# A change to a kernel

A Trainium2 kernel in raw Bass. Each change is traced through the code before it is run; then its result is given, and at the end why.

## The inputs

From the reference program:

~~~python
kernel_name = 'mk_seq_preln_d1_jaxref_r8_7ce3b1'
~~~

The reference program's inputs, by name, type and shape:

~~~text
L0_attn_x: float32 [4, 1024, 128]
L0_attn_Wqkv: float32 [128, 384]
L0_attn_Wout: float32 [128, 128]
L0_ffn_group_centroids: float32 [8, 128]
L0_ffn_expert_centroids: float32 [32, 128]
L0_ffn_bias: float32 [32]
L0_ffn_wg: float32 [32, 128, 256]
L0_ffn_wu: float32 [32, 128, 256]
L0_ffn_wd: float32 [32, 256, 128]
L0_ffn_sg: float32 [128, 256]
L0_ffn_su: float32 [128, 256]
L0_ffn_sd: float32 [256, 128]
~~~

## The kernel

This version passes the check below. Parts that the changes do not touch are left out, as marked.

~~~python
from collections import namedtuple
from contextlib import ExitStack
import concourse.bass as bass
from concourse import mybir
F32 = mybir.dt.float32
F32R = mybir.dt.float32r
BF16 = mybir.dt.bfloat16
U32 = mybir.dt.uint32
ALU = mybir.AluOpType
ACT = mybir.ActivationFunctionType
AX = mybir.AxisListType
P = 128
H, DH, WIN = 16, 8, 64
HALF = DH // 2
STRIP = 64
NS = P // STRIP
NG = H // NS
# ... lines 18 to 21 left out
PW = 2 * P
NX = 4
NU = PW // P * H // 4
NEG = -1e30
NE, NGR, TOPG, TOPK = 32, 8, 4, 4
# ... lines 27 to 32 left out
def constants(N, T):
    import numpy as np
    cap = max(1, int(N / NE * TOPK * 1.25))
# ... lines 36 to 42 left out
    for s in range(NS):
        for part in range(2):
            head_rows[STRIP * s + part * NG:STRIP * s + (part + 1) * NG] = np.eye(NG)
    fields = {
        "ident": np.eye(P),
        "before": (p[:, None] < p[None, :]),
        "maskq": np.where((kb > p[:, None] % WIN) & (kb <= p[:, None] % WIN + WIN), 0.0, NEG),
        "eye2": (kb % WIN == p[:, None] % WIN),
        "head_rows": head_rows,
        "zero": np.zeros((P, 1)),
        "pen": np.where(p % STRIP == PEN_ROW, NEG, 0.0)[:, None],
        "numbers": np.tile(np.arange(NE), (P, 1)),
        "first": np.tile(np.arange(NE) * (cap // P), (P, 1)),
        "limit": np.tile((np.arange(NE) + 1) * cap, (P, 1)),
        "pair": ((p[:, None, None] * (N // P) + np.arange(N // P)[None, :, None]) * TOPK + np.arange(TOPK)).reshape(P, -1),
# ... lines 58 to 60 left out
    at, where = 0, {}
# ... lines 62 to 64 left out
    return np.concatenate([np.asarray(a, np.float32) for a in fields.values()], 1), where, cap
def block_kernel(nc, x, w_qkv, w_out, group_c, expert_c, bias, w_g, w_u, w_d, s_g, s_u, s_d, const, out, where, cap):
    BT, T, D = x.shape
    N = BT * T
    NT = N // P
    NP = N // PW
    NSLOT = NE * cap
    ST = cap // P
    ROW = D + 2
    OOB = float(1 << 20)
    QK_SCALE = float(DH) ** -0.5
    CH = cap // 2
    TAB = where["cos"][0]
    SHARED_EARLY = 2
# ... lines 79 to 86 stand in the diff
    slots_d = nc.dram_tensor("expert_slots", [NSLOT, ROW], F32, kind="Internal").ap()
    pairs_d = nc.dram_tensor("pair_results", [N * TOPK, D], F32, kind="Internal").ap()
    q_d = nc.dram_tensor("rotated_queries", [NP, NPART, DH, NS, NG * PW], BF16, kind="Internal").ap()
    k_d = nc.dram_tensor("rotated_keys", [NP, NPART, DH, NS, NG * (WIN + PW)], BF16, kind="Internal").ap()
    slots_v = slots_d.rearrange("(e p j) c -> e p (j c)", p=P, j=ST)
    pairs_v = pairs_d.rearrange("(p t k) d -> t p (k d)", p=P, k=TOPK)
    with ExitStack() as ctx:
        def sb(name, shape, dt=F32, stack=None):
            return (stack or ctx).enter_context(nc.sbuf_tensor(name, shape, dt))
        def sem(name):
            return ctx.enter_context(nc.semaphore(name))
        bank_pairs = [ctx.enter_context(nc.psum_tensor(f"banks{i}", [P, 2, 512], F32)) for i in range(4)]
        bank = [bank_pairs[i // 2][:, i % 2] for i in range(8)]
        x_all = sb("x_all", [P, NT, D])
        xT_all = sb("xT_all", [P, WIN + N])
        xfT_all = xT_all[:, WIN:WIN + N]
# ... lines 103 to 109 left out
        wqkv = sb("wqkv", [P, 3 * D])
        wp = sb("wp", [P, 2, D])
        wsw = sb("wsw", [P, 2, D])
        wout = sb("wout", [P, D])
# ... lines 114 to 119 left out
        mT = sb("mT", [P, PW], BF16)
        cent = sb("cent", [NGR + NE, D])
        cent_sq = sb("cent_sq", [NGR + NE, D])
# ... lines 123 to 135 left out
        xn = sb("xn", [P, 2, D])
        ta = sb("ta", [P, 2, PW])
        tb = sb("tb", [P, 2, PW])
        rr = sb("rr", [P, 2, PW])
        r1 = sb("r1", [P, 2, PW])
        parts = sb("parts", [P, 2, 3, 2, WIN + PW], BF16)
        tabs = sb("tabs", [P, 2, T])
        mx = sb("mx", [P, 2, NS, NG])
        mp = sb("mp", [P, 2, NS, STRIP], BF16)
        pvT = sb("pvT", [P, 2, 512])
        rec = sb("rec", [P, 2, H])
        on = sb("on", [P, 2, D])
        oT = sb("oT", [P, PW])
        xfe = sb("xfe", [P, NB, 2, TOPK, ROW])
        sc = sb("sc", [P, 2, NGR + NE])
        es = sb("es", [P, 2, NE])
# ... lines 152 to 159 left out
        ed4 = sb("ed4", [P, 2, TOPK])
        ex4 = sb("ex4", [P, 2, TOPK])
        exs = sb("exs", [P, 2])
        exr = sb("exr", [P, 2])
        oh = sb("oh", [P, 2, TOPK, NE])
# ... lines 165 to 167 left out
        ohp = sb("ohp", [P, 2, TOPK, NE])
        sidx = sb("sidx", [P, NB, 2, TOPK], U32)
        sgw = sb("sgw", [P, FF])
        suw = sb("suw", [P, FF])
        sdw = sb("sdw", [P, 2, D])
        wgu = sb("wgu", [P, 2, 2, FF])
        wdn = sb("wdn", [P, 2, 2, D])
        fill = sb("fill", [P, ST, ROW])
        zero = sb("zero", [P, TOPK * D])
        xg = sb("xg", [P, 2, ST, ROW])
        ypair = sb("ypair", [P, 2, ST, 2])
        yidx = sb("yidx", [P, 2, ST], U32)
        with ExitStack() as attention_only:
            qS = sb("qS", [P, NX, NG, PW], BF16, attention_only)
            kS = sb("kS", [P, NX, NG, WIN + PW], BF16, attention_only)
            pt = sb("pt", [P, NU, 512], F32, attention_only)
            vals = sb("vals", [P, 2, 2, 2, H, 32], F32, attention_only)
        wgu_parts = sb("wgu_parts", [P, 2, 2, 2, FF], F32R)
        xgT_parts = sb("xgT_parts", [P, 2, 2, cap], F32R)
        hact = sb("hact", [P, 2, 2, cap])
        sact = sb("sact", [P, 2, 2, 512])
        yout = sb("yout", [P, 2, ST, D])
        rload = sb("rload", [P, NR, TOPK, D])
        results = [rload[:, 2 * c:2 * c + 2] for c in range(NR // 2)]
        names = """const_loaded tab_loaded x_first x_loaded wqkv_loaded attn_w_loaded w_loaded cent_loaded fill_done zero_done
        filled zeroed cent_sum cent_len cent_unit centT_done centT_evac casts pick_cast fills swapped strip_fill strip_pen key_lead
        ln1 n_pow xn_ready xnT_done xnT_evac proj_done rope_c rope_s rope_sum split_hi split_rest split_mid split_lo
        qk_written v_done v_evac v_prev vals_zero p1_scores p1_reduced negm mT_done mT_evac
        p2_scores exp_done pv_done pv_evac pvT_done recip onorm oT_done oT_evac wout_done x1_ready ln2 w_pow xf_ready xf_copied
        xfT_done xfT_evac router_done sc_ready route gate_exp gate_done sel_ready acc_ready pos_done
        pos_read slots slot_ready sh_gu sh_act sh_mul sh_down sh_added
        xgT_done xgT_hi xgT_lo wgu_hi wgu_lo gu_done h_act h_mul down_done y_evac ypair_ready yidx_ready half_sum comb_step stored""".split()
        S = namedtuple("Semaphores", names)(*[sem(n) for n in names])
        strips = [sem(f"strips{b}") for b in range(NX)]
        dispatched = [sem(f"dispatched{b}") for b in range(NB)]
        wgu_arrived = [sem(f"wgu_arrived{b}") for b in range(2)]
        wdn_arrived = [sem(f"wdn_arrived{b}") for b in range(2)]
        xg_arrived = [sem(f"xg_arrived{b}") for b in range(2)]
        y_sent = [sem(f"y_sent{b}") for b in range(2)]
        r_arrived = [sem(f"r_arrived{b}") for b in range(NR // 2)]
        def wait(eng, s, value):
            if not (isinstance(value, int) and value < 1):
                eng.wait_ge(s, value)
# ... lines 211 to 234 left out
        def _(sp):
            sp.dma_start(x_all[:, 0:4, :], x_v[:, 0:4, :]).then_inc(S.x_first, 16)
            sp.dma_start(cst[:, :], const[:, 0:TAB]).then_inc(S.const_loaded, 16)
            sp.dma_start(tabs[:, :, :], const[:, TAB:TAB + 2 * T].rearrange("p (w t) -> p w t", w=2))\
              .then_inc(S.tab_loaded, 16)
            sp.wait_ge(S.wqkv_loaded, 16)
            sp.dma_start(x_all[:, 4:NT, :], x_v[:, 4:NT, :]).then_inc(S.x_loaded, 16)
            def load_wgu(e, c):
                sp.dma_start(wgu[:, c, 0], w_g[e]).then_inc(wgu_arrived[c], 16)
                sp.dma_start(wgu[:, c, 1], w_u[e]).then_inc(wgu_arrived[c], 16)
            def load_wdn(e, c):
# ... lines 246 to 257 stand in the diff
                        sp.wait_ge(S.key_lead, m + 1)
                    rows = to[m, first:first + step * (count - 1) + 1:step].rearrange("n d s (g t) -> (d s g) n t", g=NG)
# ... lines 260 to 266 stand in the diff
                write_part(m, 0)
                sp.wait_ge(S.split_mid, m + 1)
                write_part(m, 1)
                sp.wait_ge(S.split_lo, m + 1)
                write_part(m, 2)
                wait(sp, S.p2_scores, NU * (m - NX + 1))
                sp.wait_ge(S.qk_written, 16 * 6 * (m + 1))
                for strip, given in ((qS, q_d), (kS, k_d)):
# ... lines 275 to 286 stand in the diff
                    sp.dma_start(sdw[:, :, :], s_d.rearrange("(c p) n -> p c n", c=2)).then_inc(S.w_loaded, 16)
# ... lines 288 to 293 stand in the diff
                load_slots(e, e)
            def reload(e, c):
                sp.wait_ge(S.xgT_done, 2 * (e - 1))
                sp.wait_ge(S.ypair_ready, e - 1)
                load_slots(e, c)
                sp.wait_ge(S.wgu_lo, e - 1)
                load_wgu(e, c)
            def reload_down(e, c):
                sp.wait_ge(S.down_done, e - 1)
                load_wdn(e, c)
            reload(2, 0)
            with sp.Fori(0, (NE - 4) // 2) as i:
# ... lines 306 to 311 left out
            for b in range(2):
                sp.wait_ge(y_sent[b], 16 * ST * (NE // 2))
            sp.wait_ge(S.zeroed, 16 * NZERO)
            pairs_in = pairs_d.rearrange("(p t k) d -> p t (k d)", p=P, k=TOPK)
            def load_results(q):
                c = q % (NR // 2)
                sp.dma_start(results[c].rearrange("p t k d -> p (t k d)"),
# ... lines 319 to 321 left out
            for q in range(NR // 2, NT // 2):
                sp.wait_ge(S.comb_step, CSTEPS * (q - NR // 2 + 1))
                load_results(q)
        @block.gpsimd
        def _(pool):
            g = nc.gpsimd
            g.memset(mhalf[:, :], -0.5).then_inc(S.cent_len, 1)
            g.memset(fill[:, :, 0:D], 0.0).then_inc(S.fill_done, 1)
            g.memset(fill[:, :, D:D + 1], OOB).then_inc(S.fill_done, 1)
            g.memset(fill[:, :, D + 1:ROW], 0.0).then_inc(S.fill_done, 1)
            g.memset(qS[:, :, :, :].rearrange("p x g t -> p (x g t)").bitcast(F32), 1.0019378662109375).then_inc(S.strip_fill, 1)
            g.memset(zero[:, :], 0.0).then_inc(S.zero_done, 1)
            g.memset(xT_all[:, 0:WIN], 0.0).then_inc(S.fills, 1)
            g.memset(mp[:, :, :, :], 0.0).then_inc(S.fills, 1)
            def step(n, f, p, s, w, r, z):
# ... lines 337 to 342 left out
                def paced(maxima_done):
                    if p is not None:
                        pool.wait_ge(S.p1_reduced, NU * p + maxima_done)
                        hold(pool)
                def first_power():
                    pool.wait_ge(S.ln1, 5 * n + 5)
                    if n == 0:
                        pool.wait_ge(S.cent_len, 1)
# ... lines 351 to 353 left out
                if n == 0:
                    pool.wait_ge(S.cent_sum, 1)
                    g.tensor_scalar(cent_n[:, 1:2], cent_n[:, 0:1], 1e-24, None, ALU.max).then_inc(S.cent_len, 1)
                    pool.wait_ge(S.cent_len, 2)
                    g.tensor_tensor(cent_n[:, 2:3], cent_n[:, 1:2], mhalf[0:NGR + NE, 0:1], ALU.pow)\
                     .then_inc(S.cent_len, 1)
                    pool.wait_ge(S.vals_zero, 1)
                    g.memset(vals[:, :, :, :, :, DH:DH + 1], 1.0).then_inc(S.fills, 1)
# ... lines 362 to 369 left out
                    dispatch(y, 1, 2)
                    if f is not None:
                        pool.wait_ge(S.rope_sum, f + 1)
                        hold(pool)
                    dispatch(y, 1, 3)
# ... lines 375 to 382 stand in the diff
                    pool.wait_ge(S.slot_ready, z + 1)
                    hold(pool)
                    paced(6)
                    dispatch(z, 0, 0)
                    if w is not None:
# ... lines 388 to 396 left out
                    if p is None:
                        for k in range(TOPK):
# ... lines 399 to 404 left out
            pool.wait_ge(S.zeroed, 16 * NZERO)
            def scatter(e, c, more):
                pool.wait_ge(S.yidx_ready, e + 1)
                for j in range(ST):
                    if j == 3 and more:
                        pool.wait_ge(S.h_mul, 4 * e + 8)
                    pool.wait_ge(S.y_evac, ST * e + (j + 1))
                    hold(pool)
                    g.indirect_dma_start(
                        out=pairs_d, out_offset=bass.IndirectOffsetOnAxis(ap=yidx[:, c, j:j + 1], axis=0),
                        in_=yout[:, c, j, :], in_offset=None, bounds_check=N * TOPK - 1,
# ... lines 416 to 422 left out
        def _(act):
# ... lines 424 to 428 left out
            act.dma_start(bias_b[:, :], bias.rearrange("(o e) -> o e", o=1).broadcast_to([P, NE]))\
               .then_inc(S.attn_w_loaded, 16)
            act.wait_ge(S.cent_loaded, 32)
            a.activation(cent_sq[:, :], cent[:, :], ACT.Square, accum_out=cent_n[:, 0:1]).then_inc(S.cent_sum, 1)
            act.wait_ge(S.const_loaded, 16)
            a.copy(vals[:, :, :, :, :, :].rearrange("p x j b h c -> p (x j b h c)"),
                   field("zero").broadcast_to([P, 2 * 2 * 2 * H * 32])).then_inc(S.vals_zero, 1)
            def step(n, f, p, s, w, r, z):
                def exponentials(j, c):
                    if s is not None:
                        wait(act, S.pv_done, 2 * (s - 1) + (j + 1))
                        for st in range(NS):
# ... lines 441 to 455 stand in the diff
                exponentials(0, 0)
                if z is not None:
                    act.wait_ge(S.route, 16 * z + 15)
                    wait(act, S.gate_done, 2 * z)
                    for j in range(2):
                        a.activation(ex4[:, j], ed4[:, j], ACT.Exp, accum_out=exs[:, j:j + 1]).then_inc(S.gate_exp, 1)
                exponentials(0, 1)
                if w is not None:
                    act.wait_ge(S.oT_done, w + 1)
                    a.copy(oT[:, :], bank[7][:, 0:PW]).then_inc(S.oT_evac, 1)
                if f is not None:
                    lead = parts[:, f % 2, :, 1, 0:WIN]
                    wait(act, S.qk_written, 16 * 6 * (f - 1))
                    if f % NX:
                        act.wait_ge(S.split_lo, f)
                        a.copy(lead, parts[:, 1 - f % 2, :, 1, PW:]).then_inc(S.key_lead, 1)
                    else:
                        a.copy(lead, field("zero").unsqueeze(2).broadcast_to([P, 3, WIN])).then_inc(S.key_lead, 1)
                    act.wait_ge(S.rope_sum, f + 1)
                    wait(act, S.qk_written, 16 * 6 * (f - 1))
                    a.copy(parts[:, f % 2, 0, :, WIN:], rr[:, :, :]).then_inc(S.split_hi, 1)
                if s is None:
                    middle()
                if r is not None:
                    act.wait_ge(S.xf_ready, 2 * r + 2)
                    for j in range(2):
                        a.copy(xfe[:, r % NB, j, 1:TOPK, 0:D],
                               xfe[:, r % NB, j, 0:1, 0:D].broadcast_to([P, TOPK - 1, D])).then_inc(S.xf_copied, 1)
# ... lines 484 to 490 stand in the diff
                exponentials(1, 0)
                if p is not None:
                    act.wait_ge(S.v_done, p + 1)
                    if p == 0:
                        act.wait_ge(S.vals_zero, 1)
                        act.wait_ge(S.fills, 3)
                    wait(act, S.pv_done, 2 * (p - 1))
                    new = bank[4][:, 0:PW].rearrange("p (j h d) -> p j h d", j=2, h=H)
                    b = p % 2
                    a.copy(vals[:, b, :, 1, :, 0:DH], new).then_inc(S.v_evac, 1)
                    a.copy(vals[WIN:P, b, :, 0, :, 0:DH], new[0:WIN]).then_inc(S.v_evac, 1)
                    a.copy(vals[0:WIN, b, 1, 0, :, 0:DH], new[WIN:P, 0]).then_inc(S.v_evac, 1)
                    if p:
                        act.wait_ge(S.v_evac, 3 * p)
                        a.copy(vals[0:WIN, b, 0, 0, :, 0:DH], vals[WIN:P, 1 - b, 1, 1, :, 0:DH]).then_inc(S.v_prev, 1)
                if s is not None:
                    middle()
# ... lines 508 to 514 stand in the diff
                    a.copy(mT[:, :], bank[7][:, :].bitcast(BF16)[:, 0:PW]).then_inc(S.mT_evac, 1)
            attention_steps(step)
            def shared_step(m, _):
                if m is not None:
                    for h in range(2):
                        act.wait_ge(S.sh_gu, 4 * m.n + (2 * h + 1))
# ... lines 521 to 523 left out
            def expert_step(en, e, ed):
# ... lines 525 to 536 left out
                if ed is not None:
                    act.wait_ge(S.down_done, ed.n + 1)
                    wait(act, y_sent[ed.b], 16 * ST * ed.half)
                    act.wait_ge(S.ypair_ready, ed.n + 1)
                    hold(act)
                    for j in range(ST):
                        a.activation(yout[:, ed.b, j], bank[6 + j // 4][:, j % 4 * D:(j % 4 + 1) * D], ACT.Copy,
# ... lines 544 to 548 left out
            with act.Fori(0, NT // 2) as i:
                act.wait_ge(S.comb_step, CSTEPS * (i + 1))
                act.dma_start(out_v[:, bass.ds(2 * i, 2), :], x_all[:, bass.ds(2 * i, 2), :]).then_inc(S.stored, 16)
            act.wait_ge(S.stored, 16 * NT // 2)
        @block.tensor
        def _(pe):
# ... lines 555 to 557 left out
            def step(n, f, p, s, w, r, z):
                def first_scores(j, c):
                    u = NU * p + 4 * j + NS * c
                    if u == 0:
                        pe.wait_ge(S.casts, 6)
                        pe.wait_ge(S.centT_evac, 1)
                        pe.wait_ge(S.strip_fill, 2)
                        pe.wait_ge(S.strip_pen, 1)
                    if u == NU * p:
                        pe.wait_ge(strips[p % NX], 16 * 2 * NS * (p // NX + 1))
                    wait(pe, S.p1_reduced, u)
                    for st in range(NS):
                        rows = slice(STRIP * st, STRIP * (st + 1))
                        for hb in range(2):
                            mm(bank[st][hb * WIN:(hb + 1) * WIN, :].rearrange("p (c j) -> p c j", c=4),
                               ident_b[rows, rows], maskq_b[rows, :].unsqueeze(1).broadcast_to([STRIP, 4, P]),
                               start=True, stop=False, skip_group_check=True)
                    for i in range(4):
                        for st in range(NS):
                            rows = slice(STRIP * st, STRIP * (st + 1))
                            for hb in range(2):
                                at = j * P + hb * WIN
                                last = mm(bank[st][hb * WIN:(hb + 1) * WIN, i * P:(i + 1) * P],
                                          qS[rows, p % NX, 4 * c + i, at:at + WIN],
                                          kS[rows, p % NX, 4 * c + i, at:at + P],
                                          start=False, stop=(i == 3), skip_group_check=True)
                            if i == 3:
                                last.then_inc(S.p1_scores, 1)
                def second_scores(j, c):
                    u = NU * s + 4 * j + NS * c
                    if u == 0:
                        pe.wait_ge(S.pick_cast, 1)
                        pe.wait_ge(S.fills, 3)
                        pe.wait_ge(S.attn_w_loaded, 16 * 2)
                    if u == NU * s:
                        pe.wait_ge(S.mT_evac, s + 1)
                    wait(pe, S.exp_done, u)
                    for st in range(NS):
                        rows = slice(STRIP * st, STRIP * (st + 1))
                        mm(bank[2 + st][:, :].rearrange("p (c j) -> p c j", c=4), maskq_b[rows, :],
                           eye2_b[rows, :].unsqueeze(1).broadcast_to([STRIP, 4, P]),
                           start=True, stop=False, skip_group_check=True)
                    for i in range(4):
                        for st in range(NS):
                            rows = slice(STRIP * st, STRIP * (st + 1))
                            mm(bank[2 + st][:, i * P:(i + 1) * P], pick[rows, 4 * c + i, :], mT[rows, j * P:(j + 1) * P],
                               start=False, stop=False, skip_group_check=True)
                    for i in range(4):
                        for hb in range(2):
                            for st in range(NS):
                                rows = slice(STRIP * st, STRIP * (st + 1))
                                at = j * P + hb * WIN
                                last = mm(bank[2 + st][:, i * P + hb * WIN:i * P + (hb + 1) * WIN],
                                          kS[rows, s % NX, 4 * c + i, at:at + P],
                                          qS[rows, s % NX, 4 * c + i, at:at + WIN], start=False,
# ... lines 613 to 623 stand in the diff
                                for st in range(NS):
                                    h = NS * (4 * c + ii) + st
# ... lines 626 to 632 stand in the diff
                def norm_turned():
                    pe.wait_ge(S.xn_ready, 2 * f + 2)
                    if z is not None:
                        pe.wait_ge(S.sc_ready, z + 1)
                    wait(pe, S.rope_s, f)
                    for j in range(2):
                        last = nc.tensor.transpose(bank[5][:, j * P:(j + 1) * P], xn[:, j], ident)
                    last.then_inc(S.xnT_done, 1)
                def projection_swapped():
                    pe.wait_ge(S.xnT_evac, f + 1)
                    if f == 0:
                        pe.wait_ge(S.swapped, 6)
                    for c in range(2):
                        last = mm(bank[5][:, c * PW:(c + 1) * PW], wsw[:, c], xT_all[:, WIN + f * PW:WIN + (f + 1) * PW],
                                  start=True, stop=True)
                    last.then_inc(S.proj_done, 1)
                def projection():
# ... lines 650 to 654 left out
                    for c in range(2):
                        last = mm(bank[4][:, c * PW:(c + 1) * PW], wp[:, c], xT_all[:, WIN + f * PW:WIN + (f + 1) * PW],
                                  start=True, stop=True)
                    last.then_inc(S.proj_done, 1)
                    if f == 0:
                        pe.wait_ge(S.cent_unit, 1)
                        nc.tensor.transpose(bank[0][:, 0:NGR + NE], cent_sq[:, :], ident[0:NGR + NE, 0:NGR + NE])\
                          .then_inc(S.centT_done, 1)
                if f is not None and s is None:
                    norm_turned()
                    projection_swapped()
                    projection()
# ... lines 667 to 672 stand in the diff
                    for j in range(2):
                        for q in range(4):
# ... lines 675 to 684 stand in the diff
                    pe.wait_ge(S.v_evac, 3 * min(z + 4, NP))
                    both = bank[4][:, 0:2 * NE].rearrange("p (j e) -> p j e", j=2)
                    m = marks[:, z % 2]
                    mm(both, before_b[:, :], m[:, 1:3], start=True, stop=False, skip_group_check=True)
                    mm(both, ones_b[:, :], m[:, 0:1].broadcast_to([P, 2, NE]), start=False, stop=False,
# ... lines 690 to 698 left out
                if s is not None:
                    second_scores(0, 1)
                if w is not None:
                    pe.wait_ge(S.onorm, w + 1)
                    for j in range(2):
                        last = nc.tensor.transpose(bank[7][:, j * P:(j + 1) * P], on[:, j], ident)
                    last.then_inc(S.oT_done, 1)
                if p is not None:
                    first_scores(1, 0)
# ... lines 708 to 715 stand in the diff
                        last = mm(bank[7][:, PW + j * D:PW + (j + 1) * D], oT[:, j * P:(j + 1) * P], wout[:, :],
                                  start=True, stop=True)
                    last.then_inc(S.wout_done, 1)
                if r is not None:
                    pe.wait_ge(S.xf_ready, 2 * r + 2)
# ... lines 721 to 724 left out
                    for j in range(2):
                        last = nc.tensor.transpose(bank[5][:, j * P:(j + 1) * P], xfe[:, r % NB, j, 0, 0:D], ident)
                    last.then_inc(S.xfT_done, 1)
                if s is not None:
                    second_scores(1, 0)
                if p is not None:
# ... lines 731 to 735 left out
                    for j in range(2):
                        at = WIN + p * PW + j * P
                        last = mm(bank[4][:, j * D:(j + 1) * D], xT_all[:, at:at + P], wqkv[:, 2 * D:3 * D],
                                  start=True, stop=True)
                    last.then_inc(S.v_done, 1)
                if p is not None:
                    first_scores(1, 1)
                if r is not None:
                    pe.wait_ge(S.xfT_evac, r + 1)
                    for j in range(2):
                        at = PW + j * (NGR + NE)
                        last = mm(bank[5][:, at:at + NGR + NE], xfT_all[:, r * PW + j * P:r * PW + (j + 1) * P],
                                  centT[:, :], start=True, stop=True)
# ... lines 749 to 756 stand in the diff
                        pe.wait_ge(S.x1_ready, w + 1)
                    for j in range(2):
                        last = nc.tensor.transpose(bank[7][:, :].bitcast(BF16)[:, j * P:(j + 1) * P],
                                                   mp[:, j].rearrange("p s c -> p (s c)"), ident_b[:, :])
                    last.then_inc(S.mT_done, 1)
            attention_steps(step)
            pe.wait_ge(S.w_loaded, 16 * 3)
            pe.wait_ge(S.p1_reduced, NU * NP)
            pe.wait_ge(S.exp_done, NU * NP)
            pe.wait_ge(S.pos_read, NP)
            pe.wait_ge(S.sc_ready, NP)
            pe.wait_ge(S.pv_evac, 2 * NP)
            pe.wait_ge(S.x1_ready, NP)
            def shared_step(m, md):
                if m is not None:
                    for h in range(2):
                        cols = slice(h * P, (h + 1) * P)
                        wait(pe, S.sh_act, 2 * m.n + (h - 1) if not isinstance(m.n, int) or m.n else 0)
                        mm(bank[h][:, :], sgw[:, cols], xfT_all[:, bass.ts(m.n, 512)], start=True, stop=True)\
                          .then_inc(S.sh_gu, 1)
                        wait(pe, S.sh_mul, 2 * m.n + (h - 1) if not isinstance(m.n, int) or m.n else 0)
                        mm(bank[2 + h][:, :], suw[:, cols], xfT_all[:, bass.ts(m.n, 512)], start=True, stop=True)\
                          .then_inc(S.sh_gu, 1)
                if md is not None:
                    pe.wait_ge(S.sh_mul, 2 * md.n + 2)
                    wait(pe, S.sh_added, md.n - 1)
                    for j in range(4):
                        for h in range(2):
                            last = mm(bank[4 + md.b][:, j * D:(j + 1) * D], sact[:, md.b, h, j * P:(j + 1) * P],
                                      sdw[:, h, :], start=(h == 0), stop=(h == 1))
                    last.then_inc(S.sh_down, 1)
            shared_steps(shared_step, 0, SHARED_EARLY)
            pe.wait_ge(S.sh_added, SHARED_EARLY)
            def expert_step(en, e, ed):
                def gate_up(ch):
                    for h in range(2):
                        for w in range(2):
                            wait(pe, (S.h_act, S.h_mul)[w],
                                 4 * e.n + (2 * ch + h - 1) if not isinstance(e.n, int) or e.n else 2 * ch + h - 1)
                            for wp, xp in ((0, 0), (0, 1), (1, 0)):
                                last = mm(bank[2 + 2 * w + h][:, 0:CH],
# ... lines 798 to 800 left out
                            last.then_inc(S.gu_done, 1)
                if en is not None:
                    pe.wait_ge(xg_arrived[en.b], 16 * (en.half + 1))
                    wait(pe, S.xgT_lo, 2 * en.n)
                    for j in range(ST):
                        tt = nc.tensor.transpose(bank[j // 4][:, j % 4 * P:(j % 4 + 1) * P], xg[:, en.b, j, 0:D],
                                                 ident[:, :])
                        if j == 3 or j == ST - 1:
# ... lines 809 to 814 left out
                if ed is not None:
                    pe.wait_ge(wdn_arrived[ed.b], 16 * (ed.half + 1))
                    pe.wait_ge(S.h_mul, 4 * ed.n + 4)
                    wait(pe, S.y_evac, ST * ed.n)
                    for j in range(ST):
                        for h in range(2):
                            last = mm(bank[6 + j // 4][:, j % 4 * D:(j % 4 + 1) * D],
                                      hact[:, ed.b, h, j * P:(j + 1) * P], wdn[:, ed.b, h, :],
                                      start=(h == 0), stop=(h == 1))
                    last.then_inc(S.down_done, 1)
# ... lines 825 to 831 left out
        def _(dve):
            v = nc.vector
            v.memset(ones_b[:, :], 1.0).then_inc(S.casts, 1)
            v.memset(kS[:, :, :, :].rearrange("p x g t -> p (x g t)").bitcast(F32), 0.0).then_inc(S.strip_fill, 1)
            dve.wait_ge(S.x_first, 16)
            def step(n, f, p, s, w, r, z):
# ... lines 838 to 858 left out
                def maxima(j, c):
                    dve.wait_ge(S.p1_scores, NU * p + 4 * j + NS * (c + 1))
                    v.tensor_reduce(mx[:, j, :, 4 * c:4 * c + 4], bank_pairs[0][:, :, :].rearrange("p s (c j) -> p s c j", c=4),
                                    AX.X, ALU.max).then_inc(S.p1_reduced, NS)
                top = mx[:, :, :, :].rearrange("p j s g -> p (j s) g")
                minus_part = lambda part: mp[:, :, :, part * NG:(part + 1) * NG].rearrange("p j s g -> p (j s) g")
                def minus():
                    dve.wait_ge(S.p1_reduced, NU * (p + 1))
                    wait(dve, S.mT_done, p)
                    if p == 0:
                        dve.wait_ge(S.fills, 3)
# ... lines 870 to 873 left out
                def rotate():
# ... lines 875 to 877 left out
                    for q, (t, bk, done) in ((1, (tb, bank[5], S.rope_s)), (0, (ta, bank[4], S.rope_c))):
                        dve.wait_ge(S.proj_done, 2 * f + 2 - q)
                        v.tensor_tensor(t[:, :, :], bk[:, :].rearrange("p (c t) -> p c t", c=2),
                                        tabs[:, q:q + 1, at:at + PW].broadcast_to([P, 2, PW]), ALU.mult).then_inc(done, 1)
# ... lines 882 to 885 left out
                def rest():
                    dve.wait_ge(S.split_hi, f + 1)
                    wait(dve, S.split_mid, f)
                    v.tensor_tensor(r1[:, :, :], rr[:, :, :], parts[:, f % 2, 0, :, WIN:], ALU.subtract).then_inc(S.split_rest, 1)
                def low():
                    dve.wait_ge(S.split_mid, f + 1)
                    wait(dve, S.qk_written, 16 * 6 * (f - 1))
                    v.tensor_tensor(parts[:, f % 2, 2, :, WIN:], r1[:, :, :], parts[:, f % 2, 1, :, WIN:], ALU.subtract).then_inc(S.split_lo, 1)
                def normalise():
                    sums = bank_pairs[3][:, :, :].rearrange("p j (h d) -> p j h d", h=H)
                    dve.wait_ge(S.pvT_done, 2 * w + 2)
# ... lines 897 to 899 left out
                    v.tensor_tensor(on[:, :, :].rearrange("p j (h d) -> p j h d", h=H), sums[:, :, :, 0:DH],
                                    rec[:, :, :].unsqueeze(3).broadcast_to([P, 2, H, DH]), ALU.mult).then_inc(S.onorm, 1)
# ... lines 902 to 915 left out
                def lengths():
# ... lines 917 to 923 left out
                    v.scalar_tensor_tensor(ve[:, 1], ve[:, 0], float(D), var, ALU.mult, ALU.mult).then_inc(S.ln2, 1)
                    dve.wait_ge(S.ln2, 8 * w + 7)
                    v.tensor_scalar(pin[:, 1], ve[:, 1], 1e-24, None, ALU.max).then_inc(S.ln2, 1)
                def second_norm():
                    dve.wait_ge(S.w_pow, r + 1)
                    wait(dve, dispatched[r % NB], 16 * 2 * TOPK * (r // NB))
# ... lines 930 to 932 left out
                def scores():
# ... lines 934 to 940 left out
                    v.tensor_tensor(es[:, :, :], sc[:, :, NGR:NGR + NE],
                                    bias_b[:, :].unsqueeze(1).broadcast_to([P, 2, NE]), ALU.add).then_inc(S.route, 1)
# ... lines 943 to 957 left out
                def masked():
                    dve.wait_ge(S.route, 16 * r + 7)
                    v.tensor_scalar(gpen[:, :, :], gsel[:, :, :], 1e9, -1e9, ALU.mult, ALU.add).then_inc(S.route, 1)
                    v.tensor_tensor(by_group(es2[:, :, :]), by_group(es[:, :, :]),
                                    gsel[:, :, :].unsqueeze(3).broadcast_to([P, 2, NGR, EPG]), ALU.mult)\
                     .then_inc(S.route, 1)
                    dve.wait_ge(S.route, 16 * r + 9)
                    v.tensor_tensor(by_group(es[:, :, :]), by_group(es2[:, :, :]),
                                    gpen[:, :, :].unsqueeze(3).broadcast_to([P, 2, NGR, EPG]), ALU.add)\
                     .then_inc(S.route, 1)
                def experts():
                    dve.wait_ge(S.route, 16 * r + 10)
                    for j in range(2):
                        hold(dve)
                        v.max(em8[:, j], es[:, j]).then_inc(S.route, 1)
                    for j in range(2):
                        dve.wait_ge(S.route, 16 * r + 11 + j)
                        hold(dve)
                        v.max_index(ei8[:, j], em8[:, j], es[:, j]).then_inc(S.route, 1)
                    wait(dve, S.gate_exp, 2 * r)
                    v.tensor_tensor(ed4[:, :, :], em8[:, :, 0:TOPK], em8[:, :, 0:1].broadcast_to([P, 2, TOPK]),
                                    ALU.subtract).then_inc(S.route, 1)
                def mark():
                    dve.wait_ge(S.route, 16 * r + 14)
                    v.tensor_tensor(oh[:, :, :, :], numbers.unsqueeze(1).unsqueeze(1).broadcast_to([P, 2, TOPK, NE]),
                                    ei8[:, :, 0:TOPK].unsqueeze(3).broadcast_to([P, 2, TOPK, NE]), ALU.is_equal)\
# ... lines 984 to 996 left out
                def places():
                    dve.wait_ge(S.pos_done, z + 1)
                    both = bank[4][:, 0:2 * NE].rearrange("p (j e) -> p j e", j=2)
                    v.tensor_tensor(over[:, :, :], both, field("limit").unsqueeze(1).broadcast_to([P, 2, NE]), ALU.is_ge)\
# ... lines 1001 to 1004 left out
                def chosen():
                    dve.wait_ge(S.pos_read, z + 1)
                    v.tensor_tensor(ohp[:, :, :, :], oh[:, :, :, :],
                                    place[:, :, :].unsqueeze(2).broadcast_to([P, 2, TOPK, NE]), ALU.mult).then_inc(S.slots, 1)
                    dve.wait_ge(S.slots, 2 * z + 2)
                    wait(dve, dispatched[z % NB], 16 * 2 * TOPK * (z // NB))
                    with nc.allow_low_precision("one whole number and zeros"):
                        v.tensor_reduce(sidx[:, z % NB], ohp[:, :, :, :], AX.X, ALU.add).then_inc(S.slot_ready, 1)
                def gates():
# ... lines 1014 to 1016 left out
                    v.tensor_tensor(xfe[:, z % NB, :, :, D + 1], ex4[:, :, :],
                                    exr[:, :].unsqueeze(2).broadcast_to([P, 2, TOPK]), ALU.mult).then_inc(S.gate_done, 1)
                def at(m, operation, *args):
                    if m is not None:
                        operation(*args)
                if s is None:
                    at(n, first_stats)
                    at(f, rotate)
                    at(f, rest)
                    at(n, first_norm)
# ... lines 1027 to 1035 stand in the diff
                at(z, gates)
                if s is not None:
                    at(n, first_stats)
                at(p, maxima, 1, 0)
                if s is not None:
# ... lines 1041 to 1056 left out
                if n == 0:
                    dve.wait_ge(S.wqkv_loaded, 16)
                    for w in range(2):
                        given = wqkv[:, w * D:(w + 1) * D].rearrange("p (g s c i) -> p c i s g", s=NS, c=2, i=HALF)
                        into = wsw[:, w].rearrange("p (c i s g) -> p c i s g", c=2, i=HALF, s=NS)
                        for c in range(2):
                            v.tensor_copy(into[:, c], given[:, 1 - c]).then_inc(S.swapped, 1)
                        v.tensor_copy(wp[:, w].rearrange("p (d s g) -> p d s g", s=NS, g=NG),
                                      wqkv[:, w * D:(w + 1) * D].rearrange("p (g s d) -> p d s g", s=NS, d=DH))\
                         .then_inc(S.swapped, 1)
                    dve.wait_ge(S.const_loaded, 16)
                    dve.wait_ge(S.strip_fill, 1)
                    v.tensor_copy(kS[:, 0, :, 0:WIN], field("pen").unsqueeze(2).broadcast_to([P, NG, WIN])).then_inc(S.strip_pen, 1)
                if f == 0:
                    for copy in (v.tensor_copy(ident_b[:, :], ident),
                                 v.tensor_copy(before_b[:, :], field("before")),
                                 v.tensor_copy(maskq_b[:, :], field("maskq")),
                                 v.tensor_copy(eye2_b[:, :], field("eye2")),
                                 v.tensor_copy(marks[:, 0, 0], field("first"))):
                        copy.then_inc(S.casts, 1)
                    dve.wait_ge(S.cent_len, 3)
                    v.tensor_scalar(cent_sq[:, :], cent[:, :], cent_n[:, 2:3], None, ALU.mult).then_inc(S.cent_unit, 1)
                    dve.wait_ge(S.centT_done, 1)
                    v.tensor_copy(centT[:, :], bank[0][:, 0:NGR + NE]).then_inc(S.centT_evac, 1)
            attention_steps(step)
            def shared_step(m, md):
# ... lines 1083 to 1088 left out
                if md is not None:
                    dve.wait_ge(S.sh_down, md.n + 1)
                    xs = x_all[:, bass.ds(4 * md.n, 4), :]
                    v.tensor_tensor(xs, xs, bank[4 + md.b][:, :].rearrange("p (t d) -> p t d", d=D), ALU.add)\
                     .then_inc(S.sh_added, 1)
            shared_steps(shared_step, 0, SHARED_EARLY)
            def combine(q):
# ... lines 1096 to 1098 left out
                v.tensor_tensor(two[:, :, 0:2], two[:, :, 0:2], two[:, :, 2:TOPK], ALU.add).then_inc(S.half_sum, 1)
# ... lines 1100 to 1105 left out
            def expert_step(en, e, ed):
# ... lines 1107 to 1112 left out
                if ed is not None:
                    dve.wait_ge(S.ypair_ready, ed.n + 1)
                    wait(dve, y_sent[ed.b], 16 * ST * ed.half)
                    v.tensor_copy(yidx[:, ed.b], ypair[:, ed.b, :, 0]).then_inc(S.yidx_ready, 1)
                if en is not None:
                    dve.wait_ge(xg_arrived[en.b], 16 * (en.half + 1))
                    wait(dve, S.gu_done, 8 * (en.n - 1))
                    hi, lo = xgT_parts[:, en.b, 0], xgT_parts[:, en.b, 1]
                    halves = ((bank[0], 0, 4 * P), (bank[1], 4 * P, cap))
                    for q, (bk, at, to) in enumerate(halves):
                        dve.wait_ge(S.xgT_done, 2 * en.n + (q + 1))
                        v.tensor_copy(hi[:, at:to], bk[:, 0:to - at]).then_inc(S.xgT_hi, 1)
# ... lines 1125 to 1136 left out
                if en is not None:
                    wait(dve, S.yidx_ready, en.n - 1)
                    wait(dve, S.y_evac, ST * (en.n - 1))
                    v.tensor_copy(ypair[:, en.b], xg[:, en.b, :, D:ROW]).then_inc(S.ypair_ready, 1)
# ... lines 1141 to 1154 left out
def kernel(**inputs):
# ... lines 1156 to 1166 left out
    const, where, cap = constants(shape[0] * shape[1], shape[1])
# ... lines 1168 to 1173 left out
~~~

## The check

Each version is built for the chip and then run in the instruction-level simulator with its race detector on. The run must end, and the outputs must be finite and agree with the reference within bounds. A version can fail by a data race, a semaphore race, a deadlock, NaN or inf, wrong values, a read of memory that it has not written, or a refusal by the build. The simulator fills memory that was never written with NaN and refuses most reads of bytes that still belong to an earlier tile. The race detector takes semaphore waits and drains, with what follows from them, as order. Queue order serves between TensorE's matmuls and transposes, except in the row-tile case below; on another engine it does not order a compute instruction's write after an earlier compute instruction's read, whatever the distance. It also counts as data races, when nothing orders them, two engines on one PSUM bank and 32-partition quadrant, reads included; two matmuls from different row tiles of one tiling mode into one bank and quadrant; and two Pool instructions in which different Q7 cores both read or both write the same 16 partitions, the cores being counted from each operand's start partition. A wait on an engine's compute instruction covers its earlier compute instructions. Most reads of SBUF or PSUM bytes last written under another tensor's name are refused, padding included.

## Change 1, to the kernel above

~~~diff
--- before.py
+++ after.py
@@ -79,8 +79,10 @@
     NR = 16
     CSTEPS = 2
     NB = 3
-    NZERO = NT
-    NFILL = NE
+    NZERO = 8
+    FILL_ROWS = (0, 52, 103, P)
+    NFILL = 4
+    assert all(n * ST >= PW * k for k, n in enumerate(FILL_ROWS[:3])) and cap <= 3 * PW
     assert D == P and cap % P == 0 and NT % 2 == 0 and H * DH == D and T % PW == 0 and T // PW == NX
     x_v = x.rearrange("b (t p) d -> p (b t) d", p=P)
     out_v = out.rearrange("b (t p) d -> p (b t) d", p=P)
@@ -246,12 +248,18 @@
                 sp.dma_start(wdn[:, c], w_d[e].rearrange("(h p) n -> p h n", p=P)).then_inc(wdn_arrived[c], 16)
             def load_slots(e, c):
                 sp.dma_start(xg[:, c].rearrange("p j c -> p (j c)"), slots_v[e]).then_inc(xg_arrived[c], 16)
-            def zero_pairs(ts):
-                for t in ts:
-                    sp.dma_start(pairs_v[t], zero[:, :]).then_inc(S.zeroed, 16)
-            def fill_slots(es):
-                for e in es:
-                    sp.dma_start(slots_v[e], fill[:, :, :].rearrange("p j c -> p (j c)")).then_inc(S.filled, 16)
+            def zero_pairs():
+                per = NT // NZERO
+                for i in range(NZERO):
+                    sp.dma_start(pairs_d.rearrange("(p t k) d -> p t (k d)", p=P, k=TOPK)[:, i * per:(i + 1) * per],
+                                 zero[:, :].unsqueeze(1).broadcast_to([P, per, TOPK * D])).then_inc(S.zeroed, 16)
+            def fill_slots(part, first, last):
+                per = NE // NFILL
+                lo, hi = FILL_ROWS[part:part + 2]
+                for i in range(first, last):
+                    sp.dma_start(slots_v[i * per:(i + 1) * per, lo:hi].rearrange("e p c -> p e c"),
+                                 fill[lo:hi, :, :].rearrange("p j c -> p (j c)").unsqueeze(1)
+                                 .broadcast_to([hi - lo, per, ST * ROW])).then_inc(S.filled, 16)
             def write_part(m, a):
                 for w, (to, (first, step, count), lead) in enumerate(((q_d, Q_SLOTS[a], WIN), (k_d, K_SLOTS[a], 0))):
                     if w and a == 0:
@@ -260,7 +268,7 @@
                     sp.dma_start(rows, parts[:, m % 2, a, w, lead:].unsqueeze(1)
                                  .broadcast_to([P, count, WIN + PW - lead])).then_inc(S.qk_written, 16)
             sp.wait_ge(S.fill_done, 3)
-            fill_slots(range(0, 8))
+            fill_slots(0, 0, 2)
             sp.wait_ge(S.strip_fill, 2)
             for m in range(NP):
                 sp.wait_ge(S.split_hi, m + 1)
@@ -275,12 +283,10 @@
                     for s in range(NS):
                         sp.dma_start(strip[STRIP * s:STRIP * s + PEN_ROW, m % NX].rearrange("p g t -> p (g t)"),
                                      given[m, :, :, s].rearrange("r d t -> (r d) t")).then_inc(strips[m % NX], 16)
-                if m < 3:
-                    fill_slots(range(8 * (m + 1), 8 * (m + 2)))
-                if 3 <= m < 11:
-                    if m == 3:
-                        sp.wait_ge(S.zero_done, 1)
-                    zero_pairs(range(4 * (m - 3), 4 * (m - 2)))
+                if m < 2:
+                    fill_slots(0, 2 + m, 3 + m)
+                elif m < 2 * len(FILL_ROWS) - 2:
+                    fill_slots(m // 2, m % 2 * 2, m % 2 * 2 + 2)
                 if m == NX:
                     sp.dma_start(sgw[:, :], s_g).then_inc(S.w_loaded, 16)
                     sp.dma_start(suw[:, :], s_u).then_inc(S.w_loaded, 16)
@@ -288,6 +294,8 @@
                     for e in range(2):
                         load_wgu(e, e)
                         load_wdn(e, e)
+            sp.wait_ge(S.zero_done, 1)
+            zero_pairs()
             for b in range(NB):
                 sp.wait_ge(dispatched[b], 16 * 2 * TOPK * len(range(b, NP, NB)))
             for e in range(2):
@@ -375,8 +383,8 @@
                 if n is not None and s is not None:
                     first_power()
                 if z is not None:
-                    if z == 0:
-                        pool.wait_ge(S.filled, 16 * NFILL)
+                    if z < len(FILL_ROWS) - 1:
+                        pool.wait_ge(S.filled, 16 * NFILL * (z + 1))
                     pool.wait_ge(S.xf_copied, 3 * z + 3)
                     pool.wait_ge(S.xf_ready, 2 * z + 2)
                     pool.wait_ge(S.gate_done, 2 * z + 2)
@@ -441,15 +449,16 @@
                             u = 4 * j + NS * c + st
                             act.wait_ge(S.p2_scores, NU * s + (u + 1))
                             a.activation(pt[:, u], bank[2 + st][:, :], ACT.Exp, scale=QK_SCALE).then_inc(S.exp_done, 1)
-                def values_out(j):
-                    if s is not None:
-                        act.wait_ge(S.pv_done, 2 * s + (j + 1))
-                        wait(act, S.pvT_done, 2 * s - 1 + j)
+                def values_out(m, j):
+                    if m is not None:
+                        act.wait_ge(S.pv_done, 2 * m + (j + 1))
+                        wait(act, S.pvT_done, 2 * m - 1 + j)
                         a.copy(pvT[:, j], bank[6][:, :]).then_inc(S.pv_evac, 1)
                 def middle():
                     if f is not None:
                         act.wait_ge(S.split_rest, f + 1)
                         a.copy(parts[:, f % 2, 1, :, WIN:], r1[:, :, :]).then_inc(S.split_mid, 1)
+                values_out(w, 1)
                 if f is not None:
                     act.wait_ge(S.xnT_done, f + 1)
                     a.copy(xT_all[:, WIN + f * PW:WIN + (f + 1) * PW], bank[5][:, 0:PW]).then_inc(S.xnT_evac, 1)
@@ -484,7 +493,7 @@
                     a.copy(xfe[:, r % NB, :, :, D:D + 1],
                            pair[:, 2 * TOPK * r:2 * TOPK * (r + 1)].rearrange("p (j k o) -> p j k o", j=2, o=1))\
                      .then_inc(S.xf_copied, 1)
-                values_out(0)
+                values_out(s, 0)
                 if r is not None:
                     act.wait_ge(S.xfT_done, r + 1)
                     a.copy(xfT_all[:, r * PW:(r + 1) * PW], bank[5][:, 0:PW]).then_inc(S.xfT_evac, 1)
@@ -508,7 +517,6 @@
                 if f == 1:
                     a.copy(pick[:, :, :], field("head_rows").unsqueeze(2).broadcast_to([P, NG, P])).then_inc(S.pick_cast, 1)
                 exponentials(1, 1)
-                values_out(1)
                 if p is not None:
                     act.wait_ge(S.mT_done, p + 1)
                     wait(act, S.p2_scores, NU * p)
@@ -613,11 +621,11 @@
                                           stop=(i == 3 and hb == 1), skip_group_check=True)
                                 if i == 3 and hb == 1:
                                     last.then_inc(S.p2_scores, 1)
-                def weighted_values(j, c):
-                    pe.wait_ge(S.exp_done, NU * s + 4 * j + NS * (c + 1))
+                def weighted_values(m, j, c):
+                    pe.wait_ge(S.exp_done, NU * m + 4 * j + NS * (c + 1))
                     if c == 0:
-                        wait(pe, S.pv_evac, 2 * s + j)
-                        wait(pe, S.onorm, s)
+                        wait(pe, S.pv_evac, 2 * m + j)
+                        wait(pe, S.onorm, m)
                     for i in range(0, 4, 2):
                         for hb in range(2):
                             for ii in (i, i + 1):
@@ -626,7 +634,7 @@
                                     at = ii * P + hb * WIN
                                     to = h // 4 * P + hb * WIN
                                     last = mm(bank[6][32 * (h % 4):32 * (h % 4 + 1), to:to + WIN],
-                                              vals[:, s % 2, j, hb, h, :], pt[:, 4 * j + NS * c + st, at:at + WIN],
+                                              vals[:, m % 2, j, hb, h, :], pt[:, 4 * j + NS * c + st, at:at + WIN],
                                               start=True, stop=True)
                     if c == 1:
                         last.then_inc(S.pv_done, 1)
@@ -667,6 +675,12 @@
                 if p is not None:
                     first_scores(0, 0)
                 if w is not None:
+                    weighted_values(w, 1, 1)
+                if f is not None and s is not None:
+                    norm_turned()
+                if s is not None:
+                    second_scores(0, 0)
+                if w is not None:
                     pe.wait_ge(S.pv_evac, 2 * w + 2)
                     pe.wait_ge(S.mT_evac, min(w + 2, NP))
                     wait(pe, S.x1_ready, w)
@@ -675,10 +689,6 @@
                             last = nc.tensor.transpose(bank[6 + j][:, q * P:(q + 1) * P], pvT[:, j, q * P:(q + 1) * P],
                                                        ident)
                         last.then_inc(S.pvT_done, 1)
-                if f is not None and s is not None:
-                    norm_turned()
-                if s is not None:
-                    second_scores(0, 0)
                 if z is not None:
                     pe.wait_ge(S.sel_ready, z + 1)
                     wait(pe, S.acc_ready, z)
@@ -708,8 +718,8 @@
                 if s is not None:
                     pe.wait_ge(S.v_evac, 3 * s + 3)
                     wait(pe, S.v_prev, s)
-                    weighted_values(0, 0)
-                    weighted_values(0, 1)
+                    weighted_values(s, 0, 0)
+                    weighted_values(s, 0, 1)
                 if w is not None:
                     pe.wait_ge(S.oT_evac, w + 1)
                     for j in range(2):
@@ -749,8 +759,7 @@
                     last.then_inc(S.router_done, 1)
                 if s is not None:
                     second_scores(1, 1)
-                    weighted_values(1, 0)
-                    weighted_values(1, 1)
+                    weighted_values(s, 1, 0)
                 if p is not None:
                     pe.wait_ge(S.negm, 2 * p + 2)
                     if w is not None:
@@ -1027,9 +1036,9 @@
                     at(f, low)
                 at(p, maxima, 0, 0)
                 at(r, second_norm)
-                at(w, normalise)
                 at(z, places)
                 at(z, chosen)
+                at(w, normalise)
                 at(p, maxima, 0, 1)
                 if s is not None:
                     at(f, rotate)
~~~

### Trace

1. The diff, hunk by hunk.
- Constants: NZERO 32 to 8, NFILL 32 to 4, FILL_ROWS (0, 52, 103, 128), two asserts.
- SP helpers: `zero_pairs` becomes 8 DMAs into pairs_d; `fill_slots(part, first, last)` fills a row band of eight experts per DMA into slots_d, all on `S.filled`.
- SP loop: fills spread over m = 0..5; zeroing moves after the loop.
- Pool: `S.filled` is waited at z = 0, 1, 2 with 64, 128, 192.
- ACT: `values_out(m, j)`; the j = 1 copy of bank 6 into pvT moves to the next step's start, as `values_out(w, 1)`.
- PE: `weighted_values(m, j, c)`; (1, 1) moves to the next step after `first_scores(0, 0)`; `norm_turned` and `second_scores(0, 0)` move before the pvT transposes.
- DVE: `normalise` moves behind `places` and `chosen`.

2. Sizes. The old zeroing covered 4 rows of t for m = 3..10, so NT = 32, N = 4096, NP = 16. cap = 4096/32*4*1.25 = 640, ST = 5, NU = 8. The asserts hold: 52*5 = 260 >= 256, 103*5 = 515 >= 512, 640 <= 768.

3. Do bands cover what each dispatch writes? A token gives an expert at most one slot, so step z adds at most 256 ranks per expert. Rank r lies in row r // 5. After z = 0 the largest is 255, row 51, below 52; after z = 1, 511, row 102, below 103; z = 2 reaches at most 639, row 127. The bands are sufficient if their waits mean what they say.

4. Shapes. The fill destination is `slots_v[i*8:(i+1)*8, lo:hi]` turned to [52, 8, 650], and the source is fill[0:52] broadcast over 8, the same shape. The partition is dim 0 on the SBUF side. Descriptors number 416, far below any limit. Zeroing uses [128, 4, 512] on both sides, 8 trips covering t = 0..31. `sp.wait_ge(S.zero_done, 1)` precedes it, and 16*8 is the total awaited by Pool before scattering. Zeroing comes before SP waits for `dispatched`, so no cycle appears there.

5. ACT and PE around pvT. Here w = s - 1 (`mT_evac, min(w + 2, NP)`). For w = 0: PE runs `weighted_values(0, 1, 1)`, waits exp_done 8 (previous step), and raises pv_done to 2. ACT's `values_out(0, 1)` waits 2 and raises pv_evac to 2. Later `values_out(1, 0)` waits pv_done 3 and raises pv_evac to 3. Order remains j = 0, 1 for every m. On the last trip that has a w, s is None and of the s and w parts only the w parts run. No ACT instruction of the same step is needed by `first_scores(0, 0)`, so ACT waiting first closes no cycle.

6. Could pt or vals be overwritten while (w, 1, 1) reads them? pt[:, 4:8] is rewritten by `exponentials(1, c)` behind pv_done 2(s-1)+2 = 2w+2. vals of parity w is rewritten for p = w+2 behind `wait(act, S.pv_done, 2 * (p - 1))` = 2w+2. Both waits cover the late matmul.

7. Bank 6. (s, 1, 0) writes columns 0..255 after pv_evac 2s+1 and onorm s; (s, 1, 1) writes 256..511 next step, before any transpose. The transposes keep `pe.wait_ge(S.pv_evac, 2 * w + 2)`. PE writes are queue-ordered. No other engine reads bank 6 in between.

8. `norm_turned` and `second_scores(0, 0)` now run ahead of the waits for pv_evac, mT_evac and x1_ready. The first has its own sc_ready and rope_s for bank 5; the second has mT_evac s+1 and exp_done for banks 2 and 3. Bank 7 is still written only behind the retained waits.

9. DVE. `places` needs pos_done z+1, whose PE block follows the transposes; these need ACT and x1_ready w, from the previous step, not this step's normalise. `chosen` needs dispatches of z-3. oT and weighted_values(s, 0, 0) still wait onorm w+1. No cycle shows.

10. `S.filled` remains. The old wait, 16*32, was the total. Now SP issues part 0 as DMAs 1-2 before the loop, 3 at m = 0, 4 at m = 1; part 1 as 5-6 at m = 2, 7-8 at m = 3; part 2 at m = 4, 5. Is any of part 1 issued before Pool passes `pool.wait_ge(S.filled, 16 * NFILL * (z + 1))` with z = 0, value 64? From `v_evac, 3 * min(z + 4, NP)`, z = 0 coincides with p = 4. Scores of p = 4 need strips[0] of m = 4, which SP loads after issuing fills 5 to 8. Nothing makes SP wait for Pool's test, so DMAs 5-8 may have added to the semaphore when 64 is tested.

11. Can 64 then be met without DMA 4? The Trainium skill's DMA page says that HWDGE completion is not FIFO per issuing engine, and that with two DMAs in flight on one semaphore the later one's early increments can fill the count. Dim 52 gives k = 13 and dim 51 gives k = 3, so DMA 5 adds 13 at once.

12. Does another line order DMA 4 before DMA 5? SP waits `S.qk_written, 16 * 6 * (m + 1)` at m = 2, between them. These writes span 128 partitions, k = 16, and the page's strongly ordered increment would then land after earlier writes of each engine, so silicon is probably covered. As semaphore order, though, qk_written is another semaphore, and no instruction waits on `filled` between the parts. A detector that takes only semaphore waits and drains as order sees increments 5-8 unordered with the waits at 64 and 128. Elsewhere the code gives DMA streams in flight a semaphore per slot (`strips`, `dispatched`, `xg_arrived`).

13. Weighing. The attention reordering closes by pv_done, pv_evac and onorm. The one weak place is the running count on `S.filled`, met first at z = 0 on Pool: the value 64 can be made up from different DMAs' increments. A data race of scatter against fill would follow from the same gap and rank second. The forecast is a semaphore race, with doubt left by the qk_written wait in between, which saves it if DMAs of one queue count as completing in order.

Verdict before the run: it fails with a semaphore race (chance of passing: 40 in 100).

### Result

The version failed with a semaphore race.

~~~text
SemaphoreRace: Pool (I-486) waits for semaphore $110 filled >= 64, which can be met by SP (I-58) (incremented it to 16), SP (I-59) (incremented it to 32), SP (I-76) (incremented it to 48), SP (I-92) (incremented it to 64) and also by SP (I-143) (incremented it to 144), SP (I-144) (incremented it to 160), SP (I-170) (incremented it to 176), SP (I-171) (incremented it to 192): on hardware the wait may pass after either.
~~~

## Trying a fix

Steps 10 and 11 found it. Pool's wait for 64 counts SP's I-58, I-59, I-76 and I-92; the named rivals, I-143 to I-171 reaching 144 to 192, are part 2's four fills at m = 4, 5. Each part needs its own semaphore; waits for 128 share the slip.

~~~diff
--- before.py
+++ after.py
@@ -193,5 +193,5 @@
         results = [rload[:, 2 * c:2 * c + 2] for c in range(NR // 2)]
         names = """const_loaded tab_loaded x_first x_loaded wqkv_loaded attn_w_loaded w_loaded cent_loaded fill_done zero_done
-        filled zeroed cent_sum cent_len cent_unit centT_done centT_evac casts pick_cast fills swapped strip_fill strip_pen key_lead
+        zeroed cent_sum cent_len cent_unit centT_done centT_evac casts pick_cast fills swapped strip_fill strip_pen key_lead
         ln1 n_pow xn_ready xnT_done xnT_evac proj_done rope_c rope_s rope_sum split_hi split_rest split_mid split_lo
         qk_written v_done v_evac v_prev vals_zero p1_scores p1_reduced negm mT_done mT_evac
@@ -202,4 +202,5 @@
         S = namedtuple("Semaphores", names)(*[sem(n) for n in names])
         strips = [sem(f"strips{b}") for b in range(NX)]
+        filled = [sem(f"filled{b}") for b in range(len(FILL_ROWS) - 1)]
         dispatched = [sem(f"dispatched{b}") for b in range(NB)]
         wgu_arrived = [sem(f"wgu_arrived{b}") for b in range(2)]
@@ -260,5 +261,5 @@
                     sp.dma_start(slots_v[i * per:(i + 1) * per, lo:hi].rearrange("e p c -> p e c"),
                                  fill[lo:hi, :, :].rearrange("p j c -> p (j c)").unsqueeze(1)
-                                 .broadcast_to([hi - lo, per, ST * ROW])).then_inc(S.filled, 16)
+                                 .broadcast_to([hi - lo, per, ST * ROW])).then_inc(filled[part], 16)
             def write_part(m, a):
                 for w, (to, (first, step, count), lead) in enumerate(((q_d, Q_SLOTS[a], WIN), (k_d, K_SLOTS[a], 0))):
@@ -385,5 +386,5 @@
                 if z is not None:
                     if z < len(FILL_ROWS) - 1:
-                        pool.wait_ge(S.filled, 16 * NFILL * (z + 1))
+                        pool.wait_ge(filled[z], 16 * NFILL)
                     pool.wait_ge(S.xf_copied, 3 * z + 3)
                     pool.wait_ge(S.xf_ready, 2 * z + 2)
~~~

Each part has four fills of 16, so 64 on `filled[z]` is that semaphore's whole total and no uncounted increment remains. Pool has waited for parts 0 to z before scattering ranks below 256 * (z + 1), which the bands cover. Two more semaphores are needed. The remaining risks are a left-out use of `S.filled`, and a detector that takes a scatter as touching all of `slots_d` while later bands are being filled. Chance of passing: 84 in 100.

The patched version passed the check.

The run confirms that a semaphore per band removes the report and that the check finds no second fault behind it; the patched version was not run on a chip. The patch cures the fault: each wait for 64 is now the whole total of `filled[z]`, so the waits for 64 and 128 are both mended. It adds no order between bands and gives up no part of the change, for two more semaphores. The feared scatter report did not come.

## Why change 1 failed

A wait for at least a count tolerates an increment that it did not count, and that could meet the count in place of one that it did, only if that increment is ordered after the wait, or after the increments that were counted. The check's message reports the breach. Before the change, `S.filled` was also shared by all fills, but Pool waited once for the total, 16 * 32 = 512, so no increment was left uncounted.

Chip harm is unclear (not run). The Trainium skill's DMA page says that DMAs in flight sharing a semaphore can fill each other's counts; the `qk_written` wait between bands may shield these if its writes use all 16 engines.

The trace in hindsight. The forecast was right. Step 10 decided it: one running count with nothing making SP wait for Pool's test. Steps 10 to 12 look at DMAs 5 to 8, while the message lists DMAs 9 to 12, the band that step 10 mentions as m = 4 and 5 but does not pursue; the message does not settle how 5 to 8 stand. Step 12 sets increments 5 to 8 against the wait at 128 as well, but that wait counts them; the increments that it leaves uncounted are those of DMAs 9 to 12. Step 1 counts two asserts where the diff adds one with two conditions, which changes nothing. Step 10's link of z = 0 to p = 4 leans on the step schedule, which is left out. The scatter-against-fill race of step 13 is not in the patched version, where each band has its own full count. The doubt over `qk_written` is settled for the check as far as DMAs 9 to 12 go: the waits on it did not keep them off the list. It is not settled for the chip.

To carry over. When one wait for a DMA semaphore's total is split into waits on running totals, check for each that later DMAs on that semaphore are ordered after the wait or after the increments that it counts; otherwise add such an order or give each group its own semaphore.
